# A change to a kernel

A Trainium2 kernel in raw Bass. Each change is traced through the code before it is run; then its result is given, and at the end why.

## The inputs

From the reference program:

~~~python
kernel_name = 'mk_xattn_seq_d1_seqx_r8_4beb77'
~~~

The reference program's inputs, by name, type and shape:

~~~text
x: float32 [16, 64, 128]
ctx_1024: float32 [16, 64, 128]
L0_xattn_sa_wq: float32 [128, 128]
L0_xattn_sa_bq: float32 [128]
L0_xattn_sa_wk: float32 [128, 128]
L0_xattn_sa_bk: float32 [128]
L0_xattn_sa_wv: float32 [128, 128]
L0_xattn_sa_bv: float32 [128]
L0_xattn_sa_wo: float32 [128, 128]
L0_xattn_sa_bo: float32 [128]
L0_xattn_ca_wq: float32 [128, 128]
L0_xattn_ca_bq: float32 [128]
L0_xattn_ca_wk: float32 [128, 128]
L0_xattn_ca_bk: float32 [128]
L0_xattn_ca_wv: float32 [128, 128]
L0_xattn_ca_bv: float32 [128]
L0_xattn_ca_wo: float32 [128, 128]
L0_xattn_ca_bo: float32 [128]
L0_xattn_ln1_g: float32 [128]
L0_xattn_ln1_b: float32 [128]
L0_xattn_ln2_g: float32 [128]
L0_xattn_ln2_b: float32 [128]
L0_xattn_ln3_g: float32 [128]
L0_xattn_ln3_b: float32 [128]
L0_xattn_router_w: float32 [128, 8]
L0_xattn_router_b: float32 [8]
L0_xattn_e_w1: float32 [8, 128, 512]
L0_xattn_e_b1: float32 [8, 512]
L0_xattn_e_w2: float32 [8, 512, 128]
L0_xattn_e_b2: float32 [8, 128]
~~~

## The kernel

This version passes the check below. Parts that the changes do not touch are left out, as marked.

~~~python
from contextlib import ExitStack
import concourse.bass as bass
from concourse import mybir
F32 = mybir.dt.float32
F32R = mybir.dt.float32r
BF16 = mybir.dt.bfloat16
ALU = mybir.AluOpType
ACT = mybir.ActivationFunctionType
AX = mybir.AxisListType
P = 128
D = 128
SEQ = 64
HEADS = 16
HD = D // HEADS
EPS = 1e-5
MASKED = -1e30
def build_decoder_layer(nc, x, ctx, sa, ca, ln, router_w, router_b, w1, b1, w2, b2, out):
    NSEQ = x.shape[0]
    TILES = NSEQ * SEQ // P
    UNITS = 2 * TILES
    E, _, FF = w1.shape
    FC = FF // P
    CH = 512
    CHUNKS = TILES * P // CH
    TPC = CH // P
    STEPS = CHUNKS * E
    SCALE = float(HD) ** -0.5
    HP = HEADS // 2
    SW = HEADS * SEQ
    SETW = 2 * TPC * SW
# ... lines 31 to 36 left out
    with ExitStack() as stack:
        def sb(name, shape, dt=F32):
            return stack.enter_context(nc.sbuf_tensor(name, shape, dt))
        def ps(name, shape):
            return stack.enter_context(nc.psum_tensor(name, shape, F32))
        def sem(name):
            return stack.enter_context(nc.semaphore(name))
        scores_ps = ps("scores_ps", [P, 2, 2, 512])
        probsT_ps = ps("probsT_ps", [P, 2, 512])
        act_ps = ps("act_ps", [P, 512])
        dve_ps = ps("dve_ps", [P, 512])
        LOGITS = 256
        x_sb = sb("x_sb", [P, TILES, D])
        keysT = sb("keysT", [P, 2, NSEQ, SEQ])
        VW = 4 * HD + 2
# ... lines 52 to 67 left out
        w1_raw = sb("w1_raw", [D, 2, FF])
# ... lines 69 to 94 left out
        def early_sb(name, shape):
            return early.enter_context(nc.sbuf_tensor(name, shape, F32))
# ... lines 97 to 100 left out
        w2_hi, w2_lo = (sb(n, [P, E, FC, D], F32R) for n in ("w2_hi", "w2_lo"))
# ... lines 102 to 124 left out
        w2_in = [sem(f"w2_in{e}") for e in range(E)]
# ... lines 126 to 130 left out
        scores_ready, max_ready, shifted = sem("scores_ready"), sem("max_ready"), sem("shifted")
# ... lines 132 to 134 left out
        mixedT_ready, mixedT_used = sem("mixedT_ready"), sem("mixedT_used")
        proj_ready, summed_ready, stats_ready = sem("proj_ready"), sem("summed_ready"), sem("stats_ready")
        mv_ready, veps_ready, rstd_ready = sem("mv_ready"), sem("veps_ready"), sem("rstd_ready")
        xn_ready, xnT_ready, yT_ready = sem("xn_ready"), sem("xnT_ready"), sem("yT_ready")
# ... lines 139 to 141 left out
        logits_ready, logits_used, rchain, r_exp_in, r_exp = sem("logits_ready"), sem("logits_used"), sem("rchain"), sem("r_exp_in"), sem("r_exp")
        gate_parts_ready = sem("gate_parts_ready")
        gateT_ready, gate_rows_ready, gate_all_ready = sem("gateT_ready"), sem("gate_rows_ready"), sem("gate_all_ready")
        w2_hi_ready, w2_lo_ready, h_hi_ready, h_lo_ready = (
            sem("w2_hi_ready"), sem("w2_lo_ready"), sem("h_hi_ready"), sem("h_lo_ready"))
        gate_cast, select_ready, normed_ready, term_ready, accT_ready, accT_used = sem("gate_cast"), sem("select_ready"), sem("normed_ready"), sem("term_ready"), sem("accT_ready"), sem("accT_used")
        up_ready, gelu_ready, down_ready, acc_ready = sem("up_ready"), sem("gelu_ready"), sem("down_ready"), sem("acc_ready")
# ... lines 149 to 155 left out
        OPENING = [n for n, o in enumerate(side) if o[4] is None]
        def side_bank(n):
            if side[n][4] is not None:
                return scores_ps[:, (side[n][4] + 1) % 2, 0, :]
            return scores_ps[:, n // 2, n % 2, :] if n < 4 else probsT_ps[:, n - 4, :]
        def read_count(n):
            who = side[n][3]
            return (pro_act if who == "act" else pro_dve), sum(o[3] == who for o in side[:n + 1])
        def product(what, a, part):
            return next(n for n, o in enumerate(side) if o[:3] == (what, a, part))
        def side_of(rnd):
            return next((n for n, o in enumerate(side) if o[4] == rnd), None)
        B1_ROUND = TILES + 4
        ACT_HEADS = 6
        PARTS = [(c * TPC, TPC) for c in range(CHUNKS - 1)] + [(TILES - TPC, TPC // 2), (TILES - TPC // 2, TPC // 2)]
        LATE = len(PARTS) - 1
        def summed_bank(p):
            return probsT_ps[:, (E - 1) % 2, :] if p < LATE - 1 else scores_ps[:, 0, p - LATE + 1, :]
        cast_bank = [dve_ps, act_ps]
        def up_bank(n):
            return scores_ps[:, n % 2, n % FC // 2, :]
        EXP1_STEP, EXP2_STEP, ROWS_STEP = 2, 3, E - 2
        block = stack.enter_context(nc.Block())
        @block.sync
        def _(sp):
            half = TILES // 2
            def column(n, v):
                return sp.dma_start(col[n][:], v.rearrange("(d a) -> d a", a=1))
            def load_w(a, n):
                sp.dma_start(wqkvo[a, n][:], att[a]["w" + n]).then_inc(w_in[a, n], 16)
            def load_src(a, i):
                dst, src = ((x_sb, x_tok), (ctx_sb, ctx_tok))[a]
                sp.dma_start(dst[:, i * half:(i + 1) * half, :], src[:, i * half:(i + 1) * half, :]).then_inc(src_in[a][i], 16)
# ... lines 189 to 198 left out
            def load_w1(e):
                if e >= 2:
                    sp.wait_ge(w1_lo_ready, e - 1)
                sp.dma_start(w1_raw[:, e % 2, :], w1_v[:, e, :]).then_inc(w1_in[e], 16)
            def spread_keys(s):
                a, part = s // 2, s % 2
                sem_, v = read_count(product("K", a, part))
                sp.wait_ge(sem_, v)
                sp.wait_ge(zeroed, 1)
                if s >= 2:
                    sp.wait_ge(scores_ready, (s - 1) * TPC)
                for h in range(HEADS):
                    r = slice(h * HD, (h + 1) * HD)
                    sp.dma_start(keys_bd[r, s % 2, :, h, :], keysT[r, a, part * 8:part * 8 + 8, :]).then_inc(keys_in[s], 16)
# ... lines 213 to 239 left out
            for e in range(E):
                if e < 2:
                    sp.wait_ge(w1_lo_ready, E - 1 + e)
                else:
                    sp.wait_ge(w2_lo_ready, e - 1)
                sp.dma_start(w1_raw[:, e % 2, :].rearrange("p (k d) -> p k d", d=D), w2_v[:, e, :, :]).then_inc(w2_in[e], 16)
            for p, (i, n) in enumerate(PARTS):
                sp.wait_ge(y_ready[p], 1)
# ... lines 248 to 250 left out
        def _(act):
            def side_read(n):
                what, a, part, who, _ = side[n]
                if who != "act":
                    return
                act.wait_ge(pro_ready, n + 1)
                if what == "T":
                    nc.scalar.copy(srcT[:, a, part * 512:part * 512 + 512], side_bank(n)).then_inc(pro_act, 1)
                else:
                    act.wait_ge(col_in[f"bk{a}"], 16)
                    nc.scalar.activation(
                        keysT[:, a, part * 8:part * 8 + 8, :], side_bank(n).rearrange("p (b k) -> p b k", k=SEQ),
                        ACT.Identity, bias=col[f"bk{a}"][:]).then_inc(pro_act, 1)
            def q_copy(u):
                a = u // TILES
                act.wait_ge(q_ready, u + 1)
                act.wait_ge(col_in[f"bq{a}"], 16)
                if u >= 2:
                    act.wait_ge(scores_ready, u - 1)
                nc.scalar.activation(qT[:, u % 2, :], act_ps[:, 0:P], ACT.Identity,
                                     bias=col[f"bq{a}"][:]).then_inc(q_used, 1)
# ... lines 272 to 279 left out
            side_read(3)
            def mixedT_copy(t):
                u = t - 3
                if 0 <= u < UNITS:
                    act.wait_ge(mixedT_ready, u + 1)
                    if u >= 2:
                        act.wait_ge(proj_ready, u - 1)
                    nc.scalar.copy(mixedT[:, u % 2, :], act_ps[:, 0:P]).then_inc(mixedT_used, 1)
            def yT_copy(t):
                u = t - 4
                if u >= 0:
                    n, tile = u // TILES, u % TILES
                    act.wait_ge(xnT_ready, u + 1)
                    if u == 0:
                        act.wait_ge(lnp_in, 16 * 7)
                    nc.scalar.activation(yT[:, n, tile * P:(tile + 1) * P], act_ps[:, 0:P], ACT.Identity,
                                         bias=col[f"b{n}"][:], scale=col[f"g{n}"][:]).then_inc(yT_ready, 1)
            def weighed_copy(t):
                u = t - 2
                if 0 <= u < UNITS:
                    act.wait_ge(pv_ready, u + 1)
                    if u >= 2:
                        act.wait_ge(weighedT_ready, u - 1)
                    elif u == 0:
                        act.wait_ge(select_ready, 1)
                    nc.scalar.copy(weighed[:, u % 2, :], scores_ps[:, (t + 1) % 2, 1, :]).then_inc(weighed_ready, 1)
            def queries(t):
                if t + 1 < UNITS:
                    q_copy(t + 1)
                if t == B1_ROUND:
                    act.wait_ge(biasT_ready, 1)
                    nc.scalar.copy(bias_cols[:], act_ps[:, 128:128 + NB1 + E]).then_inc(bias_done, 1)
            def probsT_copy(t):
                u = t - 1
                if 0 <= u < UNITS:
                    if u >= 2:
                        act.wait_ge(pv_ready, u - 1)
                    for half in range(2):
                        act.wait_ge(probsT_ready, 2 * u + half + 1)
                        nc.scalar.copy(probsT[:, u % 2, half * 512:half * 512 + 512],
                                       probsT_ps[:, half, :]).then_inc(probsT_copied, 1)
            def side_stage(t):
                if side_of(t) is not None:
                    side_read(side_of(t))
            def exponentials(t):
                if t < UNITS:
                    act.wait_ge(shifted, t + 1)
                    nc.scalar.activation(probs[:, t % 2, :], probs[:, t % 2, :], ACT.Exp,
                                         scale=SCALE).then_inc(probs_ready, 1)
            def w1_leading(t):
                e = t - 2
                if 0 <= e < E:
                    act.wait_ge(w1_in[e], 16)
                    nc.scalar.copy(w1_hi[:, e, :], w1_raw[:, e % 2, :]).then_inc(w1_hi_ready, 1)
                e = t - 3 * TPC
                if 0 <= e < E:
                    act.wait_ge(w2_in[e], 16)
                    act.wait_ge(scores_ready, 3 * TPC)
                    nc.scalar.copy(w2_hi[:, e].rearrange("p k d -> p (k d)"), w1_raw[:, e % 2, :]).then_inc(w2_hi_ready, 1)
            for t in range(UNITS):
                mixedT_copy(t)
                yT_copy(t)
                weighed_copy(t)
                queries(t)
                probsT_copy(t)
                side_stage(t)
                exponentials(t)
                w1_leading(t)
            def router_exp(c, i):
                tiles = slice(c * TPC, (c + 1) * TPC)
                act.wait_ge(r_exp_in, 2 * c + i + 1)
                if i == 0:
                    nc.scalar.activation(r_buf[:, 2, tiles], r_buf[:, 1, tiles], ACT.Exp).then_inc(r_exp, 1)
                else:
                    nc.scalar.activation(r_one[:, 4, tiles], r_one[:, 3, tiles], ACT.Exp).then_inc(r_exp, 1)
            def leading(n):
                act.wait_ge(gelu_ready, n + 1)
                if n >= 2 * FC:
                    act.wait_ge(down_ready, n // FC - 1)
                nc.scalar.copy(h_hi[:, n % (2 * FC), :], h_raw[:, n % 4, :]).then_inc(h_hi_ready, 1)
            def gelu(n):
                act.wait_ge(up_ready, n + 1)
                if n >= 4:
                    act.wait_ge(h_lo_ready, n - 3)
                i = n % NB1
                nc.scalar.activation(h_raw[:, n % 4, :], up_bank(n), ACT.Gelu,
                                     bias=bias_cols[:, i:i + 1]).then_inc(gelu_ready, 1)
                if n >= 1:
                    leading(n - 1)
            def gate_copy(g):
                act.wait_ge(gate_cast, g + 1)
                if g >= 2:
                    act.wait_ge(term_ready, g - 1)
                nc.scalar.copy(gate_all[:, g % 2, :], cast_bank[g % 2][:, :]).then_inc(gate_all_ready, 1)
            def rows_copy(c):
                act.wait_ge(gateT_ready, c + 1)
                nc.scalar.copy(gate_rows[:, c * CH:(c + 1) * CH], cast_bank[0][0:2 * E, :]).then_inc(gate_rows_ready, 1)
            mixedT_copy(UNITS)
            yT_copy(UNITS)
            router_exp(0, 0)
            probsT_copy(UNITS)
            weighed_copy(UNITS)
            w1_leading(UNITS)
            router_exp(0, 1)
            gelu(0)
            mixedT_copy(UNITS + 1)
            gelu(1)
            yT_copy(UNITS + 1)
            weighed_copy(UNITS + 1)
            w1_leading(UNITS + 1)
            gelu(2)
            gelu(3)
            mixedT_copy(UNITS + 2)
            yT_copy(UNITS + 2)
            rows_copy(0)
            gelu(4)
            w1_leading(UNITS + 2)
            gelu(5)
            gelu(6)
            gelu(7)
            gate_copy(0)
            yT_copy(UNITS + 3)
            w1_leading(UNITS + 3)
            for g in range(2, STEPS):
                for n in range(g * FC, (g + 1) * FC):
                    gelu(n)
                gate_copy(g - 1)
                if g in (EXP1_STEP, EXP2_STEP):
                    router_exp(1, int(g == EXP2_STEP))
                if g == ROWS_STEP:
                    rows_copy(1)
            leading(STEPS * FC - 1)
            gate_copy(STEPS - 1)
        @block.tensor
        def _(pe):
            src_sb = [x_sb, ctx_sb]
            def side_product(n):
                what, a, part, who, rnd = side[n]
                bank = side_bank(n)
                if what == "T":
                    pe.wait_ge(src_in[a][part], 16)
                    for j in range(4):
                        mm = nc.tensor.transpose(bank[:, j * P:(j + 1) * P], src_sb[a][:, part * 4 + j, :], ident[:])
                elif what == "K":
                    s, v = read_count(product("T", a, part))
                    pe.wait_ge(s, v)
                    pe.wait_ge(w_in[a, "k"], 16)
                    mm = nc.tensor.matmul(bank, wqkvo[a, "k"][:], srcT[:, a, part * 512:part * 512 + 512],
                                          start=True, stop=True)
                else:
                    s, v = read_count(product("T", a, part // 2))
                    pe.wait_ge(s, v)
# ... lines 432 to 439 left out
            def q_product(u):
                a, tile = u // TILES, u % TILES
                pe.wait_ge(w_in[a, "q"], 16)
                if a == 0:
                    rhs = srcT[:, 0, tile * P:(tile + 1) * P]
                    if tile % TPC == 0:
                        s, v = read_count(product("T", 0, tile // TPC))
                        pe.wait_ge(s, v)
                else:
                    pe.wait_ge(yT_ready, tile + 1)
                    rhs = yT[:, 0, tile * P:(tile + 1) * P]
                nc.tensor.matmul(act_ps[:, 0:P], wqkvo[a, "q"][:], rhs, start=True, stop=True).then_inc(q_ready, 1)
            pe.wait_ge(consts, 2)
# ... lines 453 to 458 left out
            def scores(t, half):
                if t >= UNITS:
                    return
                slot = t % 2
                a, s = t // TILES, t // TPC
                if half == 0:
                    pe.wait_ge(q_used, t + 1)
                    if s == 0:
                        pe.wait_ge(spread_act, ACT_HEADS)
                        pe.wait_ge(spread_dve, HEADS - ACT_HEADS)
                    else:
                        pe.wait_ge(keys_in[s], 16 * HEADS)
                    if t < 2:
                        for n in OPENING[2 * t:2 * t + 2]:
                            pe.wait_ge(*read_count(n))
                    else:
                        pe.wait_ge(shifted, t - 1)
                        if t >= 3:
                            pe.wait_ge(weighed_ready, t - 2)
                    if side_of(t - 1) is not None:
                        pe.wait_ge(*read_count(side_of(t - 1)))
                o = scores_ps[:, slot, half, :]
                if a == 0:
                    nc.tensor.matmul(o, ident_bf[:], mask_bf[:], start=True, stop=False, skip_group_check=True)
                for b in range(2):
                    mm = nc.tensor.matmul(
                        o[b * SEQ:(b + 1) * SEQ, :], qT[:, slot, b * SEQ:(b + 1) * SEQ],
                        keys_bd[:, s % 2, 2 * (t % TPC) + b, half * HP:(half + 1) * HP, :],
                        start=(a == 1), stop=True, skip_group_check=True)
                if half == 1:
                    mm.then_inc(scores_ready, 1)
            def mixed_transpose(t):
                u, w = t - 4, t - 3
                if 0 <= w < UNITS:
                    pe.wait_ge(mixed_ready, w + 1)
                    if u - 1 >= 0:
                        pe.wait_ge(yT_ready, u)
                    nc.tensor.transpose(act_ps[:, 0:P], mixed[:, w % 2, :], ident[:]).then_inc(mixedT_ready, 1)
            def project(t):
                w = t - 3
                if 0 <= w < UNITS:
                    pe.wait_ge(mixedT_used, w + 1)
                    pe.wait_ge(w_in[w // TILES, "o"], 16)
                    nc.tensor.matmul(dve_ps[:, 0:D], mixedT[:, w % 2, :], wqkvo[w // TILES, "o"][:],
                                     start=True, stop=True).then_inc(proj_ready, 1)
            def xn_transpose(t):
                u = t - 4
                if u >= 0:
                    pe.wait_ge(xn_ready, u + 1)
                    nc.tensor.transpose(act_ps[:, 0:P], xn[:, u % 2, :], ident[:]).then_inc(xnT_ready, 1)
            def side_stage(t):
                if side_of(t) is not None:
                    if t >= 1:
                        pe.wait_ge(shifted, t)
                    else:
                        for n in OPENING[2:4]:
                            pe.wait_ge(*read_count(n))
                    side_product(side_of(t))
            def weigh(t):
                v, other = t - 2, (t + 1) % 2
                if 0 <= v < UNITS:
                    a, tile = v // TILES, v % TILES
                    pe.wait_ge(probsT_copied, 2 * v + 2)
                    pe.wait_ge(pro_dve, read_count(product("V", a, tile // 2))[1])
                    pe.wait_ge(shifted, min(t, UNITS))
                    for hp in range(HP):
                        r = (hp % 2) * SEQ
                        mm = nc.tensor.matmul(
                            scores_ps[r:r + VW, other, 1, (hp // 2) * P:(hp // 2 + 1) * P],
                            vals[:, a, tile, hp, :], probsT[:, v % 2, hp * P:(hp + 1) * P], start=True, stop=True)
                    mm.then_inc(pv_ready, 1)
            def queries(t):
                u, w = t - 4, t - 3
                if t + 1 < UNITS:
                    if u >= 0:
                        pe.wait_ge(yT_ready, u + 1)
                    elif w >= 0:
                        pe.wait_ge(mixedT_used, w + 1)
                    if t == B1_ROUND:
                        pe.wait_ge(bias_in, 16 * 2)
                        nc.tensor.transpose(act_ps[:, 128:128 + NB1 + E], bias_rows[:],
                                            ident[0:NB1 + E, 0:NB1 + E]).then_inc(biasT_ready, 1)
                    q_product(t + 1)
            def probs_transpose(t):
                p = t - 1
                if 0 <= p < UNITS:
                    pe.wait_ge(probs_ready, p + 1)
                    for half in range(2):
                        if p >= 1:
                            pe.wait_ge(probsT_copied, 2 * p - 1 + half)
                        else:
                            pe.wait_ge(*read_count(OPENING[4 + half]))
                        for j in range(4):
                            hp = half * 4 + j
                            mm = nc.tensor.transpose(probsT_ps[:, half, j * P:(j + 1) * P],
                                                     probs[:, p % 2, hp * P:(hp + 1) * P], ident[:])
                        mm.then_inc(probsT_ready, 1)
            def logits(t):
                u = t - 4
                if u >= TILES:
                    tile = u % TILES
                    if u == TILES:
                        pe.wait_ge(small_in, 16 * 4)
                        pe.wait_ge(bias_done, 1)
                    pe.wait_ge(yT_ready, u + 1)
                    if t + 1 < UNITS:
                        pe.wait_ge(q_used, t + 2)
                    mm = nc.tensor.matmul(act_ps[:, LOGITS + tile * E:LOGITS + (tile + 1) * E],
                                          yT[:, 1, tile * P:(tile + 1) * P], rw_sb[:], start=True, stop=True)
                    if tile % TPC == TPC - 1:
                        mm.then_inc(logits_ready, 1)
            def weighed_transpose(t):
                v, w = t - 2, t - 3
                if 0 <= v < UNITS:
                    pe.wait_ge(weighed_ready, v + 1)
                    if w >= 0:
                        pe.wait_ge(summed_ready, w + 1)
                    for r in range(4):
                        mm = nc.tensor.transpose(dve_ps[:, r * P:(r + 1) * P], weighed[:, v % 2, r * P:(r + 1) * P], ident[:])
                    mm.then_inc(weighedT_ready, 1)
            for t in range(UNITS):
                scores(t, 0)
                mixed_transpose(t)
                scores(t, 1)
                project(t)
                xn_transpose(t)
                side_stage(t)
                weigh(t)
                queries(t)
                probs_transpose(t)
                weighed_transpose(t)
                logits(t)
            def up(n):
                c, e, k = n // FC // E, n // FC % E, n % FC
                pe.wait_ge(w1_lo_ready, e + 1)
                pe.wait_ge(y2T_lo_ready, (c + 1) * TPC)
                if n < 2:
                    pe.wait_ge(shifted, UNITS - 1 + n)
                elif n < 4:
                    pe.wait_ge(weighed_ready, UNITS + 2 - n)
                else:
                    pe.wait_ge(gelu_ready, n - FC + 1)
                f = slice(k * P, (k + 1) * P)
                tok = slice(c * CH, (c + 1) * CH)
                nc.tensor.matmul(up_bank(n), w1_hi[:, e, f], y2T_hi[:, tok], start=True, stop=False)
                nc.tensor.matmul(up_bank(n), w1_hi[:, e, f], y2T_lo[:, tok], start=False, stop=False)
                nc.tensor.matmul(up_bank(n), w1_lo[:, e, f], y2T_hi[:, tok], start=False, stop=True).then_inc(up_ready, 1)
            def down(g):
                e = g % E
                pe.wait_ge(w2_lo_ready, e + 1)
                if g >= 2:
                    pe.wait_ge(term_ready, g - 1)
                if g == E + 1:
                    pe.wait_ge(accT_used, 1)
                halves = 2 if g == STEPS - 1 else 1
                for half in range(halves):
                    t = slice(half * CH // 2, (half + 1) * CH // 2) if halves == 2 else slice(0, CH)
                    if half == 1:
                        pe.wait_ge(term_ready, g)
                    for k in range(FC):
                        n = g * FC + k
                        pe.wait_ge(h_lo_ready, n + 1)
                        for i, (w, h) in enumerate(((w2_hi, h_hi), (w2_lo, h_hi), (w2_hi, h_lo))):
                            mm = nc.tensor.matmul(probsT_ps[:, (g + half) % 2, t], w[:, e, k, :], h[:, n % (2 * FC), t],
                                                  start=(k == 0 and i == 0), stop=(k == FC - 1 and i == 2))
                    mm.then_inc(down_ready, 1)
            def cast_gate(g):
                c, e = g // E, g % E
                if g == 0:
                    pe.wait_ge(select_ready, 1)
                if g == 1:
                    pe.wait_ge(yT_ready, UNITS)
                    pe.wait_ge(logits_used, CHUNKS)
                if g >= 2:
                    pe.wait_ge(gate_all_ready, g - 1)
                pe.wait_ge(gate_rows_ready, 1 if g < ROWS_STEP else CHUNKS)
                nc.tensor.matmul(cast_bank[g % 2][:, :], select[:, e, :], gate_rows[:, c * CH:(c + 1) * CH],
                                 start=True, stop=True).then_inc(gate_cast, 1)
            def transpose_sum(p):
                i, n = PARTS[p]
                pe.wait_ge(acc_ready, {LATE: STEPS + 1, LATE - 1: STEPS}.get(p, (p + 1) * E))
                for j in range(n):
                    mm = nc.tensor.transpose(summed_bank(p)[:, j * P:(j + 1) * P],
                                             acc[:, (i + j) * P:(i + j + 1) * P], ident[:])
                mm.then_inc(accT_ready, 1)
            def gate_transpose(c):
                pe.wait_ge(gate_parts_ready, 2 * (c + 1))
                if c == 0:
                    pe.wait_ge(summed_ready, UNITS)
                else:
                    pe.wait_ge(gate_all_ready, ROWS_STEP - 1)
                for j in range(TPC):
                    mm = nc.tensor.transpose(cast_bank[0][0:2 * E, j * P:(j + 1) * P],
                                             gate_parts[:, c * TPC + j].bitcast(F32).rearrange("p n e -> p (n e)"), ident[:])
                mm.then_inc(gateT_ready, 1)
            pe.wait_ge(logits_used, 1)
            mixed_transpose(UNITS)
            up(0)
            project(UNITS)
            xn_transpose(UNITS)
            probs_transpose(UNITS)
            weigh(UNITS)
            up(1)
            logits(UNITS)
            weighed_transpose(UNITS)
            mixed_transpose(UNITS + 1)
            project(UNITS + 1)
            xn_transpose(UNITS + 1)
            weigh(UNITS + 1)
            logits(UNITS + 1)
            weighed_transpose(UNITS + 1)
            up(2)
            up(3)
            mixed_transpose(UNITS + 2)
            up(4)
            project(UNITS + 2)
            xn_transpose(UNITS + 2)
            up(5)
            logits(UNITS + 2)
            gate_transpose(0)
            up(6)
            up(7)
            cast_gate(0)
            xn_transpose(UNITS + 3)
            logits(UNITS + 3)
            for g in range(1, STEPS + 1):
                if 2 <= g < STEPS:
                    for n in range(g * FC, (g + 1) * FC):
                        up(n)
                if g >= 2:
                    cast_gate(g - 1)
                down(g - 1)
                if g == ROWS_STEP:
                    gate_transpose(1)
                if g == E + 1:
                    transpose_sum(0)
            transpose_sum(1)
            transpose_sum(2)
        @block.vector
        def _(dve):
            def side_read(n):
                what, a, part, who, _ = side[n]
                if who != "dve":
                    return
                dve.wait_ge(pro_ready, n + 1)
                if what == "T":
                    nc.vector.tensor_copy(srcT[:, a, part * 512:part * 512 + 512], side_bank(n)).then_inc(pro_dve, 1)
                    return
                dve.wait_ge(bv_in[a], 16)
# ... lines 708 to 717 left out
            def zero_vals(a):
                nc.vector.memset(vals[:, a].rearrange("p t h v -> p (t h v)"), 0.0).then_inc(vals_zeroed[a], 1)
                dve.wait_ge(vals_zeroed[a], 1)
                for par in range(2):
                    nc.vector.memset(vals[par * SEQ:(par + 1) * SEQ, a, :, :, 4 * HD + par], 1.0).then_inc(vals_zeroed[a], 1)
# ... lines 723 to 730 left out
            side_read(5)
            def residual(t):
                w = t - 3
                if 0 <= w < UNITS:
                    n, tile = w // TILES, w % TILES
                    dve.wait_ge(proj_ready, w + 1)
                    if w == 0:
                        dve.wait_ge(res0_ready, 1)
                    if n == 1:
                        dve.wait_ge(res_ready, tile + 1)
                    nc.vector.tensor_tensor(summed[:, w % 2, :], dve_ps[:, 0:D], res[:, n, tile, :],
                                            ALU.add).then_inc(summed_ready, 1)
                    dve.wait_ge(summed_ready, w + 1)
                    nc.vector.bn_stats(stats[:, w % 2, :], summed[:, w % 2, :]).then_inc(stats_ready, 1)
                    dve.wait_ge(stats_ready, w + 1)
                    nc.vector.bn_aggr(mv[:, w % 2, :], stats[:, w % 2, :]).then_inc(mv_ready, 1)
                    dve.wait_ge(mv_ready, w + 1)
                    nc.vector.tensor_scalar(veps[:, w % 2:w % 2 + 1], mv[:, w % 2, 1:2], EPS, None,
                                            ALU.add).then_inc(veps_ready, 1)
            def maximum(t):
                if t < UNITS:
                    dve.wait_ge(scores_ready, t + 1)
                    nc.vector.tensor_reduce(top[:, t % 2, :],
                                            scores_ps[:, t % 2].rearrange("p a (h k) -> p (a h) k", k=SEQ),
                                            AX.X, ALU.max).then_inc(max_ready, 1)
            def side_stage(t):
                if side_of(t) is not None:
                    side_read(side_of(t))
            def shift(t):
                if t < UNITS:
                    dve.wait_ge(max_ready, t + 1)
                    if t >= 2:
                        dve.wait_ge(probsT_ready, 2 * (t - 1))
                    nc.vector.tensor_tensor(
                        probs[:, t % 2, :].rearrange("p (h k) -> p h k", k=SEQ),
                        scores_ps[:, t % 2].rearrange("p a (h k) -> p (a h) k", k=SEQ),
                        top[:, t % 2, :].unsqueeze(2).broadcast_to((P, HEADS, SEQ)), ALU.subtract).then_inc(shifted, 1)
            def normalise(t):
                w = t - 3
                if 0 <= w < UNITS:
                    dve.wait_ge(rstd_ready, w + 1)
                    if w >= 2:
                        dve.wait_ge(xnT_ready, w - 1)
                        dve.wait_ge(gx_ready, min(w - 1, TILES))
                    nc.vector.tensor_scalar(xn[:, w % 2, :], summed[:, w % 2, :], mv[:, w % 2, 0:1],
                                            rstd[:, w % 2:w % 2 + 1], ALU.subtract, ALU.mult).then_inc(xn_ready, 1)
            def mix(t):
                u = t - 2
                if 0 <= u < UNITS:
                    dve.wait_ge(weighedT_ready, u + 1)
                    wt = dve_ps[:].rearrange("p (h x) -> p h x", x=SEQ)
                    nc.vector.reciprocal(rsum[:, u % 2, :].rearrange("p (h r) -> p h r", r=2),
                                         wt[:, :, 4 * HD:4 * HD + 2]).then_inc(rsum_ready, 1)
                    dve.wait_ge(rsum_ready, u + 1)
                    if u >= 2:
                        dve.wait_ge(mixedT_ready, u - 1)
                    for b in range(2):
                        q = slice(b * SEQ, (b + 1) * SEQ)
                        ins = nc.vector.tensor_tensor(
                            mixed[q, u % 2, :].rearrange("p (h r d) -> p h r d", h=HP, r=2),
                            wt[q, :, b * 2 * HD:(b + 1) * 2 * HD].rearrange("p h (r d) -> p h r d", r=2),
                            rsum[q, u % 2, :].rearrange("p (h r) -> p h r", r=2).unsqueeze(3).broadcast_to((SEQ, HP, 2, HD)),
                            ALU.mult)
                    ins.then_inc(mixed_ready, 1)
            for t in range(UNITS):
                maximum(t)
                residual(t)
                side_stage(t)
                shift(t)
                mix(t)
                if t == 1:
                    zero_vals(1)
                normalise(t)
            count = [0]
            def link(ins):
                count[0] += 1
                ins.then_inc(rchain, 1)
                dve.wait_ge(rchain, count[0])
            def over_experts(v):
                return v.unsqueeze(2).broadcast_to((P, TPC, E))
            def router_views(c):
                t = slice(c * TPC, (c + 1) * TPC)
                return [r_buf[:, i, t] for i in range(9)] + [r_one[:, i, t] for i in range(8)]
            ranks = rank[:].unsqueeze(1).broadcast_to((P, TPC, E))
            def router_logits(c):
                lg, sh, ex, pr, key, pick1, left, pick2, tmp, lmax, lsum, m1, dif, e21, den, gate1, gate2 = router_views(c)
                dve.wait_ge(logits_ready, c + 1)
                dve.wait_ge(small_in, 16 * 4)
                first = LOGITS + c * TPC * E
                nc.vector.tensor_tensor(lg, act_ps[:, first:first + TPC * E].rearrange("p (t e) -> p t e", e=E),
                                        rb_bc[:].unsqueeze(1).broadcast_to((P, TPC, E)), ALU.add).then_inc(logits_used, 1)
                dve.wait_ge(logits_used, c + 1)
                link(nc.vector.tensor_reduce(lmax, lg, AX.X, ALU.max))
                nc.vector.tensor_tensor(sh, lg, over_experts(lmax), ALU.subtract).then_inc(r_exp_in, 1)
            def router_picks(c):
                lg, sh, ex, pr, key, pick1, left, pick2, tmp, lmax, lsum, m1, dif, e21, den, gate1, gate2 = router_views(c)
                dve.wait_ge(r_exp, 2 * c + 1)
                link(nc.vector.tensor_reduce(lsum, ex, AX.X, ALU.add))
                link(nc.vector.reciprocal(den, lsum))
                link(nc.vector.tensor_tensor(pr, ex, over_experts(den), ALU.mult))
                link(nc.vector.tensor_reduce(m1, pr, AX.X, ALU.max))
                def pick(src, most, chosen):
                    link(nc.vector.tensor_tensor(key, src, over_experts(most), ALU.is_equal))
                    link(nc.vector.tensor_tensor(key, key, ranks, ALU.mult))
                    link(nc.vector.tensor_reduce(lmax, key, AX.X, ALU.max))
                    link(nc.vector.tensor_tensor(chosen, key, over_experts(lmax), ALU.is_equal))
                def flat(v):
                    return v.rearrange("p t e -> p (t e)")
                pick(pr, m1, pick1)
                link(nc.vector.scalar_tensor_tensor(flat(left), flat(pick1), -2.0, flat(pr), ALU.mult, ALU.add))
                link(nc.vector.tensor_reduce(lsum, left, AX.X, ALU.max))
                nc.vector.tensor_tensor(dif, lsum, m1, ALU.subtract).then_inc(r_exp_in, 1)
                pick(left, lsum, pick2)
            def router_gates(c):
                lg, sh, ex, pr, key, pick1, left, pick2, tmp, lmax, lsum, m1, dif, e21, den, gate1, gate2 = router_views(c)
                t = slice(c * TPC, (c + 1) * TPC)
                dve.wait_ge(r_exp, 2 * c + 2)
                link(nc.vector.tensor_scalar(den, e21, 1.0, None, ALU.add))
                link(nc.vector.reciprocal(gate1, den))
                link(nc.vector.tensor_tensor(gate2, gate1, e21, ALU.mult))
                link(nc.vector.tensor_tensor(pick1, pick1, over_experts(gate1), ALU.mult))
                link(nc.vector.tensor_tensor(tmp, pick2, over_experts(gate2), ALU.mult))
                link(nc.vector.tensor_tensor(gate[:, t], pick1, tmp, ALU.add))
                nc.vector.tensor_copy(gate_parts[:, t, 0, :], gate[:, t]).then_inc(gate_parts_ready, 1)
                dve.wait_ge(gate_parts_ready, 2 * c + 1)
                nc.vector.tensor_tensor(gate_parts[:, t, 1, :], gate[:, t], gate_parts[:, t, 0, :].bitcast(F32),
                                        ALU.subtract).then_inc(gate_parts_ready, 1)
            def remainder(n):
                dve.wait_ge(h_hi_ready, n + 1)
                slot = n % (2 * FC)
                nc.vector.tensor_tensor(h_lo[:, slot, :], h_raw[:, n % 4, :], h_hi[:, slot, :].bitcast(F32),
                                        ALU.subtract).then_inc(h_lo_ready, 1)
            def add_expert(g):
                c, e = g // E, g % E
                dve.wait_ge(gate_all_ready, g + 1)
                halves = 2 if g == STEPS - 1 else 1
                if e > 0:
                    dve.wait_ge(acc_ready, g)
                for half in range(halves):
                    w = CH // halves
                    t = slice(half * w, (half + 1) * w)
                    tok = slice(c * CH + half * w, c * CH + (half + 1) * w)
                    dve.wait_ge(down_ready, g + half + 1)
                    nc.vector.scalar_tensor_tensor(term[:, g % 2, t], probsT_ps[:, (g + half) % 2, t],
                                                   bias_cols[:, NB1 + e:NB1 + e + 1], gate_all[:, g % 2, t],
                                                   ALU.add, ALU.mult).then_inc(term_ready, 1)
                    dve.wait_ge(term_ready, g + half + 1)
                    nc.vector.tensor_tensor(acc[:, tok], term[:, g % 2, t], (yT[:, 1] if e == 0 else acc)[:, tok],
                                            ALU.add).then_inc(acc_ready, 1)
            l3 = [0]
            def link3(ins):
                l3[0] += 1
                ins.then_inc(l3chain, 1)
# ... lines 884 to 897 left out
                nc.vector.tensor_scalar(ve3[:, i0:i0 + n], mv3[:, i0:i0 + n, 1], EPS, None, ALU.add).then_inc(ve3_ready, 1)
                return z
            def apply(p, z):
                i0, n = PARTS[p]
                s = slice(i0, i0 + n)
                dve.wait_ge(rstd3_ready, p + 1)
                for j in range(n):
                    nc.vector.tensor_scalar(normed[:, i0 + j, :], z[:, j, :], mv3[:, i0 + j, 0:1], rstd3[:, i0 + j:i0 + j + 1],
                                            ALU.subtract, ALU.mult).then_inc(normed_ready, 1)
                if p == LATE:
                    dve.wait_ge(normed_ready, i0 + n)
                    link3(nc.vector.tensor_tensor(normed[:, s], normed[:, s],
                                                  bc["g2"][:].unsqueeze(1).broadcast_to((P, n, D)), ALU.mult))
                    dve.wait_ge(l3chain, l3[0])
                    nc.vector.tensor_tensor(y3[:, s, :], normed[:, s],
                                            bc["b2"][:].unsqueeze(1).broadcast_to((P, n, D)), ALU.add).then_inc(y_ready[p], 1)
            router_logits(0)
            residual(UNITS)
            router_picks(0)
            normalise(UNITS)
            mix(UNITS)
            router_gates(0)
            residual(UNITS + 1)
            normalise(UNITS + 1)
            mix(UNITS + 1)
            remainder(0)
            remainder(1)
            residual(UNITS + 2)
            remainder(2)
            normalise(UNITS + 2)
            remainder(3)
            remainder(4)
            remainder(5)
            remainder(6)
            remainder(7)
            for g in range(1, STEPS):
                if g >= 2:
                    for n in range(g * FC, (g + 1) * FC):
                        remainder(n)
                add_expert(g - 1)
                if g == 1:
                    router_logits(1)
                if g == EXP1_STEP:
                    router_picks(1)
                if g == EXP2_STEP:
                    router_gates(1)
                if g == E + 1:
                    z0 = statistics(0)
                if g == E + 2:
                    apply(0, z0)
            add_expert(STEPS - 1)
            z1 = statistics(1)
            z2 = statistics(2)
            apply(1, z1)
            apply(2, z2)
        @block.gpsimd
        def _(pool):
            gc = [0]
            def link(ins):
                gc[0] += 1
                ins.then_inc(chain_g, 1)
                pool.wait_ge(chain_g, gc[0])
# ... lines 960 to 1003 left out
            pool.wait_ge(consts, 5)
            def w2_remainder(e):
                pool.wait_ge(w2_hi_ready, e + 1)
                nc.gpsimd.tensor_tensor(w2_lo[:, e].rearrange("p k d -> p (k d)"), w1_raw[:, e % 2, :],
                                        w2_hi[:, e].bitcast(F32).rearrange("p k d -> p (k d)"),
                                        ALU.subtract).then_inc(w2_lo_ready, 1)
            for u in range(UNITS):
                n, tile = u // TILES, u % TILES
                pool.wait_ge(veps_ready, u + 1)
                nc.gpsimd.tensor_tensor(rstd[:, u % 2:u % 2 + 1], veps[:, u % 2:u % 2 + 1], neg_half[:, 0:1],
                                        ALU.pow).then_inc(rstd_ready, 1)
                if n == 0:
                    pool.wait_ge(xn_ready, u + 1)
                    nc.gpsimd.tensor_tensor(gx[:], xn[:, u % 2, :], bc["g0"][:], ALU.mult).then_inc(gx_ready, 1)
                    pool.wait_ge(gx_ready, u + 1)
                    nc.gpsimd.tensor_tensor(res[:, 1, tile, :], gx[:], bc["bo1"][:], ALU.add).then_inc(res_ready, 1)
                    pool.wait_ge(w1_hi_ready, tile + 1)
                    nc.gpsimd.tensor_tensor(w1_lo[:, tile, :], w1_raw[:, tile % 2, :], w1_hi[:, tile, :].bitcast(F32),
                                            ALU.subtract).then_inc(w1_lo_ready, 1)
                else:
                    pool.wait_ge(yT_ready, u + 1)
                    c = slice(tile * P, (tile + 1) * P)
                    nc.gpsimd.tensor_copy(y2T_hi[:, c], yT[:, 1, c]).then_inc(y2T_hi_ready, 1)
                    pool.wait_ge(y2T_hi_ready, tile + 1)
                    nc.gpsimd.tensor_tensor(y2T_lo[:, c], yT[:, 1, c], y2T_hi[:, c].bitcast(F32),
                                            ALU.subtract).then_inc(y2T_lo_ready, 1)
                    if tile > 0:
                        w2_remainder(tile - 1)
            w2_remainder(E - 1)
            def deviation(p):
                i0, n = PARTS[p]
                pool.wait_ge(ve3_ready, p + 1)
                nc.gpsimd.tensor_tensor(rstd3[:, i0:i0 + n], ve3[:, i0:i0 + n], neg_half[:, 0:n],
                                        ALU.pow).then_inc(rstd3_ready, 1)
            def scale_and_shift(p):
                i0, n = PARTS[p]
                s = slice(i0, i0 + n)
                pool.wait_ge(normed_ready, i0 + n)
                link(nc.gpsimd.tensor_tensor(normed[:, s], normed[:, s],
                                             bc["g2"][:].unsqueeze(1).broadcast_to((P, n, D)), ALU.mult))
                nc.gpsimd.tensor_tensor(y3[:, s, :], normed[:, s],
                                        bc["b2"][:].unsqueeze(1).broadcast_to((P, n, D)), ALU.add).then_inc(y_ready[p], 1)
            for p in range(LATE - 1):
                deviation(p)
                scale_and_shift(p)
            deviation(LATE - 1)
            deviation(LATE)
            scale_and_shift(LATE - 1)
_NAMES = ["x", "ctx_1024"] + [
# ... lines 1053 to 1055 left out
def kernel(**inputs):
# ... lines 1057 to 1061 left out
    for name in _NAMES:
        a = np.ascontiguousarray(inputs[name])
        arrays[f"in_{name}"] = a
        ap[name.replace("L0_xattn_", "")] = nc.dram_tensor(
            f"in_{name}", a.shape, mybir.dt.from_np(a.dtype), kind="ExternalInput").ap()
    shape = inputs["x"].shape
    out = nc.dram_tensor("out_0", shape, F32, kind="ExternalOutput").ap()
# ... lines 1069 to 1075 left out
~~~

## The check

Each version is built for the chip and then run in the instruction-level simulator with its race detector on. The run must end, and the outputs must be finite and agree with the reference within bounds. A version can fail by a data race, a semaphore race, a deadlock, NaN or inf, wrong values, a read of memory that it has not written, or a refusal by the build. The simulator fills memory that was never written with NaN and refuses most reads of bytes that still belong to an earlier tile. The race detector takes semaphore waits and drains, with what follows from them, as order. Queue order serves between TensorE's matmuls and transposes, except in the row-tile case below; on another engine it does not order a compute instruction's write after an earlier compute instruction's read, whatever the distance. It also counts as data races, when nothing orders them, two engines on one PSUM bank and 32-partition quadrant, reads included; two matmuls from different row tiles of one tiling mode into one bank and quadrant; and two Pool instructions in which different Q7 cores both read or both write the same 16 partitions, the cores being counted from each operand's start partition. A wait on an engine's compute instruction covers its earlier compute instructions. Most reads of SBUF or PSUM bytes last written under another tensor's name are refused, padding included.

## Change 1, to the kernel above

~~~diff
--- before.py
+++ after.py
@@ -331,11 +331,12 @@
                 if 0 <= e < E:
                     act.wait_ge(w1_in[e], 16)
                     nc.scalar.copy(w1_hi[:, e, :], w1_raw[:, e % 2, :]).then_inc(w1_hi_ready, 1)
-                e = t - 3 * TPC
-                if 0 <= e < E:
-                    act.wait_ge(w2_in[e], 16)
-                    act.wait_ge(scores_ready, 3 * TPC)
-                    nc.scalar.copy(w2_hi[:, e].rearrange("p k d -> p (k d)"), w1_raw[:, e % 2, :]).then_inc(w2_hi_ready, 1)
+                if 3 * TPC <= t < UNITS:
+                    w2_leading(t - 3 * TPC)
+            def w2_leading(e):
+                act.wait_ge(w2_in[e], 16)
+                act.wait_ge(scores_ready, 3 * TPC)
+                nc.scalar.copy(w2_hi[:, e].rearrange("p k d -> p (k d)"), w1_raw[:, e % 2, :]).then_inc(w2_hi_ready, 1)
             for t in range(UNITS):
                 mixedT_copy(t)
                 yT_copy(t)
@@ -375,35 +376,33 @@
                 act.wait_ge(gateT_ready, c + 1)
                 nc.scalar.copy(gate_rows[:, c * CH:(c + 1) * CH], cast_bank[0][0:2 * E, :]).then_inc(gate_rows_ready, 1)
             mixedT_copy(UNITS)
+            router_exp(0, 0)
+            weighed_copy(UNITS)
+            probsT_copy(UNITS)
             yT_copy(UNITS)
-            router_exp(0, 0)
-            probsT_copy(UNITS)
-            weighed_copy(UNITS)
-            w1_leading(UNITS)
+            weighed_copy(UNITS + 1)
+            mixedT_copy(UNITS + 1)
             router_exp(0, 1)
             gelu(0)
-            mixedT_copy(UNITS + 1)
             gelu(1)
             yT_copy(UNITS + 1)
-            weighed_copy(UNITS + 1)
-            w1_leading(UNITS + 1)
             gelu(2)
             gelu(3)
             mixedT_copy(UNITS + 2)
+            gelu(4)
             yT_copy(UNITS + 2)
             rows_copy(0)
-            gelu(4)
-            w1_leading(UNITS + 2)
             gelu(5)
             gelu(6)
+            gate_copy(0)
             gelu(7)
-            gate_copy(0)
             yT_copy(UNITS + 3)
-            w1_leading(UNITS + 3)
             for g in range(2, STEPS):
                 for n in range(g * FC, (g + 1) * FC):
                     gelu(n)
                 gate_copy(g - 1)
+                if g + 2 < E:
+                    w2_leading(g + 2)
                 if g in (EXP1_STEP, EXP2_STEP):
                     router_exp(1, int(g == EXP2_STEP))
                 if g == ROWS_STEP:
@@ -653,40 +652,40 @@
                 mm.then_inc(gateT_ready, 1)
             pe.wait_ge(logits_used, 1)
             mixed_transpose(UNITS)
+            weigh(UNITS)
+            project(UNITS)
+            probs_transpose(UNITS)
+            xn_transpose(UNITS)
+            weighed_transpose(UNITS)
             up(0)
-            project(UNITS)
-            xn_transpose(UNITS)
-            probs_transpose(UNITS)
-            weigh(UNITS)
+            weigh(UNITS + 1)
             up(1)
+            mixed_transpose(UNITS + 1)
             logits(UNITS)
-            weighed_transpose(UNITS)
-            mixed_transpose(UNITS + 1)
             project(UNITS + 1)
+            up(2)
             xn_transpose(UNITS + 1)
-            weigh(UNITS + 1)
+            weighed_transpose(UNITS + 1)
             logits(UNITS + 1)
-            weighed_transpose(UNITS + 1)
-            up(2)
             up(3)
             mixed_transpose(UNITS + 2)
             up(4)
             project(UNITS + 2)
             xn_transpose(UNITS + 2)
-            up(5)
             logits(UNITS + 2)
             gate_transpose(0)
+            up(5)
             up(6)
+            cast_gate(0)
             up(7)
-            cast_gate(0)
+            down(0)
             xn_transpose(UNITS + 3)
             logits(UNITS + 3)
-            for g in range(1, STEPS + 1):
-                if 2 <= g < STEPS:
+            for g in range(2, STEPS + 1):
+                if g < STEPS:
                     for n in range(g * FC, (g + 1) * FC):
                         up(n)
-                if g >= 2:
-                    cast_gate(g - 1)
+                cast_gate(g - 1)
                 down(g - 1)
                 if g == ROWS_STEP:
                     gate_transpose(1)
@@ -913,30 +912,29 @@
                                             bc["b2"][:].unsqueeze(1).broadcast_to((P, n, D)), ALU.add).then_inc(y_ready[p], 1)
             router_logits(0)
             residual(UNITS)
+            mix(UNITS)
             router_picks(0)
             normalise(UNITS)
-            mix(UNITS)
+            residual(UNITS + 1)
+            mix(UNITS + 1)
             router_gates(0)
-            residual(UNITS + 1)
             normalise(UNITS + 1)
-            mix(UNITS + 1)
+            residual(UNITS + 2)
             remainder(0)
             remainder(1)
-            residual(UNITS + 2)
+            normalise(UNITS + 2)
             remainder(2)
-            normalise(UNITS + 2)
             remainder(3)
             remainder(4)
             remainder(5)
             remainder(6)
             remainder(7)
-            for g in range(1, STEPS):
-                if g >= 2:
-                    for n in range(g * FC, (g + 1) * FC):
-                        remainder(n)
+            add_expert(0)
+            router_logits(1)
+            for g in range(2, STEPS):
+                for n in range(g * FC, (g + 1) * FC):
+                    remainder(n)
                 add_expert(g - 1)
-                if g == 1:
-                    router_logits(1)
                 if g == EXP1_STEP:
                     router_picks(1)
                 if g == EXP2_STEP:
@@ -1027,9 +1025,10 @@
                     pool.wait_ge(y2T_hi_ready, tile + 1)
                     nc.gpsimd.tensor_tensor(y2T_lo[:, c], yT[:, 1, c], y2T_hi[:, c].bitcast(F32),
                                             ALU.subtract).then_inc(y2T_lo_ready, 1)
-                    if tile > 0:
+                    if 0 < tile < TPC:
                         w2_remainder(tile - 1)
-            w2_remainder(E - 1)
+            for e in range(TPC - 1, E):
+                w2_remainder(e)
             def deviation(p):
                 i0, n = PARTS[p]
                 pool.wait_ge(ve3_ready, p + 1)
~~~

### Trace

1. Hunks in order.
   - ACT: the w2 part of `w1_leading` becomes `w2_leading(e)`. It is called for t from 3*TPC to UNITS-1, then from the g loop as `w2_leading(g + 2)`. It touches w1_raw, w2_hi, w2_in, w2_hi_ready.
   - ACT tail: weighed_copy, probsT_copy, yT_copy, mixedT_copy, gelu and gate_copy are reordered. They touch act_ps, scores_ps, probsT_ps, dve_ps.
   - PE tail: weigh, probs_transpose, weighed_transpose, mixed_transpose, logits, up and cast_gate are reordered, and `down(0)` moves out of the loop.
   - DVE tail: mix moves ahead of the router parts and of normalise; residual moves earlier; `add_expert(0)` and `router_logits(1)` leave the loop.
   - Pool: w2_remainder runs inside the loop only for tiles 1 to TPC-1, and the rest run after it.

2. Sizes. keysT is filled in two parts of 8 sequences, so NSEQ = 16, TILES = 8, UNITS = 16, CHUNKS = 2, TPC = 4. The Pool loop fills `w1_lo[:, tile, :]` for eight tiles, so E = 8 and STEPS = 16. Eight gelus precede the g=2 loop, so FC = 4. PSUM: scores_ps has four banks, probsT_ps two, act_ps one, dve_ps one.

3. Do the w2 pieces still cover every e, without a cycle? ACT makes e=0..3 at t=12..15, and e=4..7 at g=2..5 by `if g + 2 < E`. Pool makes 0..2 in the loop and 3..7 after it.
   - e=3 needs `sp.wait_ge(w2_lo_ready, 2)`, which is w2_remainder(1) at u=10. That needs yT_ready 11, made by yT_copy(14), before t=15.
   - e=5 at g=3 needs w2_lo_ready 4, made by w2_remainder(3) after u=15. That needs yT_ready 16, made by yT_copy(19), before the g loop.
   - `down(4)` comes at PE g=5 and needs w2_hi 4, copied at ACT g=2 after gate_copy(1); PE issues cast_gate(1) at g=2.
   - The w1_raw slot reuse keeps its guard, because SP waits w2_lo_ready e-1 and w2_remainder itself waited w2_hi_ready.

   All eight pieces arrive.

4. PE tail, first half.
   - mixed_transpose(16): w=13, waits mixed_ready 14 and yT_ready 12, writes act_ps[:, 0:P].
   - weigh(16): v=14 into scores_ps[1,1], waits shifted 16. The old content was read by weighed_copy(14), and scores(15) waited for that with weighed_ready 13.
   - project(16) waits mixedT_used 14. dve_ps was last read by mix(15), and mixed_ready 14 covers that.
   - probs_transpose(16) waits probsT_copied 29 and 30, the two reads of p=14.
   - xn_transpose(16) writes act_ps; mixedT_used 14 has already been waited for in project(16).
   - weighed_transpose(16) waits weighed_ready 15 and summed_ready 14, so the residual(16) read of dve_ps is over.
   - up(0) goes to scores [0,0] after shifted 15.
   - weigh(17) goes to [0,1]; weighed_copy(15) is covered by weighed_ready 15.
   - up(1) goes to [1,0] after shifted 16.

   Each bank here has a wait for its last reader.

5. Next on PE: `up(1)`, `mixed_transpose(UNITS + 1)`, `logits(UNITS)`, `project(UNITS + 1)`.
   - mixed_transpose(17) has w=14, waits mixed_ready 15 and yT_ready 13, writes act_ps[:, 0:P] and increments mixedT_ready to 15.
   - ACT then runs mixedT_copy(17), u=14: `act.wait_ge(mixedT_ready, u + 1)` is 15 and `proj_ready` 13. It reads act_ps[:, 0:P] on 128 partitions.
   - logits(16) has u=12, tile=4, and writes act_ps at LOGITS+4E to LOGITS+5E: same bank, 128 token partitions.

   Question: does anything make logits(16) follow the ACT read? Its waits are `pe.wait_ge(yT_ready, u + 1)` = 13, already met before mixed_transpose(17). The small_in/bias_done branch needs u == TILES = 8, and the q_used branch needs t+1 < 16; neither is taken. `pe.wait_ge(mixedT_used, w + 1)` = 15 stands in project(17), which is one call later.

6. Could the opposite order hold, with the ACT read after logits(16)? mixedT_copy(17) waits only for the transpose's own increment and for proj_ready 13. On ACT it follows weighed_copy(17), which waits pv_ready 16 (weigh(17), earlier than the transpose) and weighedT_ready 14. None of these comes from an instruction after logits(16), so neither side orders the other.

   The columns are disjoint, 0..127 against 256 and up, but the Trainium skill's PSUM page states that a TensorE write and a ScalarE read in one bank and quadrant collide even at different addresses. The check counts that as a data race.

   In the old order logits(16) came after xn_transpose(16), its yT_ready 13 wait covered the last ACT read of act_ps, and mixed_transpose(17) came later.

7. Remaining places.
   - logits(17) follows xn_transpose(17), and its yT_ready 14 is the reader of that very write. logits(18) and logits(19) follow their xn_transpose in the same way.
   - up(2) waits weighed_ready 16 for bank [0,1]; up(3) waits 15 for [1,1].
   - cast_gate(0) on dve_ps waits gate_rows_ready 1, the rows_copy read.
   - down(0) writes probsT_ps[0], last read by probsT_copy(16); weigh(17) waited probsT_copied 32.
   - DVE: residual(17) rewrites summed slot 0, read by normalise(15). xn_transpose(16) waited xn_ready 13 before project(17), so the proj_ready 15 wait carries that order.

8. Does the new tail close a cycle before the race is reached?
   - PE weighed_transpose(16) needs weighed_copy(16), which stands behind router_exp(0,0). That needs only router_logits(0), the first call in the DVE tail.
   - weigh(17) needs probsT_copy(16), whose transposes are already issued.
   - mixed_transpose(17) needs mix(16), which follows residual(16), whose project(16) is issued.
   - Later, gelu(4) needs h_lo_ready 1. remainder(0) stands behind residual(18), which needs project(18) and hence mixedT_copy(18), placed before gelu(4).
   - gate_copy(0) needs cast_gate(0) after up(6), which needs gelu_ready 3.

   No ring of waits appears.

9. Weighing: the build sees legal operands and the same buffers. The w2 move and the other bank hand-overs hold. The one fault is logits(16) writing the act_ps bank while mixedT_copy(17) may be reading it. No semaphore orders the pair on any schedule, so a race report on act_ps is forecast, ahead of any wrong value.

Verdict before the run: it fails with a data race (chance of passing: 4 in 100).

### Result

The version failed with a data race.

~~~text
PsumBankConflict: PSUM bank conflict (core 0): Activation READ(act_ps) and the earlier PE WRITE(act_ps) both use PSUM bank 6, partitions 0-31, and nothing orders them: the earlier instruction is PE instruction #550 and engine Activation is only synchronized with PE instructions through #549.
Prior Instruction I-1888 :  PE Matmult wait:S[yT_ready]>=13 out=[dt.float32@act_ps_set+288:[[512, 128], [1, 8]]] in=[dt.float32@rw_sb_set:[[8, 128], [1, 8]], dt.float32@yT_set+1536:[[2048, 128], [1, 128]]] start_tensor_calc=True stop_tensor_calc=True tile_size=(128, 128) tile_position=(0, 0) 
Current Instruction I-519 : ACT TensorCopy wait:S[proj_ready]>=13 out=[dt.float32@mixedT_set:[[256, 128], [1, 128]]] in=[dt.float32@act_ps_set:[[512, 128], [1, 128]]]  update:S[mixedT_used]++1
~~~

## Trying a fix

Steps 5 and 6 found it: the prior PE instruction #550 is `logits(UNITS)` (yT_ready 13, columns 288 to 295), and the ACT copy waiting proj_ready 13 is `mixedT_copy(UNITS + 1)`, synchronized only through #549. Putting the product before `mixed_transpose(UNITS + 1)` lets mixedT_ready cover it.

~~~diff
--- before.py
+++ after.py
@@ -661,6 +661,6 @@
             weigh(UNITS + 1)
             up(1)
+            logits(UNITS)
             mixed_transpose(UNITS + 1)
-            logits(UNITS)
             project(UNITS + 1)
             up(2)
~~~

`logits(UNITS)` waits for yT_ready 13, so the preceding ACT read of act_ps is over; the next one waits for mixedT_ready 15, whose transpose now follows the product. That transpose already waited for yT_ready 13, so no wait is added and no cycle can arise. The later logits calls each follow their xn_transpose. What remains is a fault in left-out lines or a bank hand-over that the first report hid. Chance of passing: 88 in 100.

The patched version passed the check.

The pass confirms that the product ahead of the transpose closes the reported fault and that the rest of the new tail satisfies the check. It cures the fault and adds no wait; the patched version was not run on a chip. Given up is one position: the transpose now queues behind the router product. By the printed waits, directly after `project(UNITS + 1)` would also do, since that call waits for `mixedT_used` 15; that position was not run.

## Why change 1 failed

The deciding rule is a collision by bank and quadrant, whatever the columns, as the Trainium skill's PSUM page states. Before the change, `logits(UNITS)` stood ahead of `mixed_transpose(UNITS + 1)`, so its `yT_ready` wait covered the last ACT read.

A chip is exposed too: the PSUM page gives an error and mostly wrong data for a colliding read. Whether these two short accesses overlap in time was not run.

The trace in hindsight. The forecast was right. Step 5 decided it, by asking what makes `logits(16)` follow the ACT read and finding `mixedT_used` 15 one call late; step 6 closed the opposite order. The message bears out E = 8 through its 8-column output; the sizes in step 2 were inferred from printed loops, not from left-out lines. The failing run alone did not test the w2 move of step 3 or the freedom from deadlock in step 8 beyond its stopping point. The patched version keeps both the w2 move and, but for the one swap, the new tail, and it ran to the end.

To carry over. When calls that share a PSUM bank and 32-partition quadrant are reordered on TensorE, recheck for each write which wait orders it against each read or write by another engine, on either side of it and even at disjoint columns: a wait that was enough before a newly preceding write may be already met and say nothing about that write's reader.
